# A change to a kernel

A Trainium2 kernel in raw Bass. Each change is traced through the code before it is run; then its result is given, and at the end why.

## The inputs

From the reference program:

~~~python
kernel_name = 'mk_conv_attn_hybrid_d2_conv_nhwc256_r2_506969'
~~~

The reference program's inputs, by name, type and shape:

~~~text
x: float32 [8, 32, 25, 128]
L0_conv_W_in: float32 [512, 128]
L0_conv_conv_w: float32 [256, 4]
L0_conv_conv_b: float32 [256]
L0_conv_W_xproj: float32 [48, 256]
L0_conv_W_dt: float32 [256, 16]
L0_conv_b_dt: float32 [256]
L0_conv_A_log: float32 [256, 16]
L0_conv_D_skip: float32 [256]
L0_conv_W_out: float32 [128, 256]
L0_conv_ln_w: float32 [128]
L1_attn_W: float32 [128, 384]
L1_attn_proj_w: float32 [128, 128]
L1_attn_proj_b: float32 [128]
L1_ffn_Wr: float32 [128, 8]
L1_ffn_br: float32 [8]
L1_ffn_W1: float32 [8, 128, 256]
L1_ffn_b1: float32 [8, 256]
L1_ffn_W2: float32 [8, 256, 128]
L1_ffn_b2: float32 [8, 128]
L1_ffn_gamma: float32 [128]
L1_ffn_beta: float32 [128]
~~~

## The kernel

This version passes the check below. Parts that the changes do not touch are left out, as marked.

~~~python
import concourse.bass as bass
from concourse import mybir
from contextlib import ExitStack
class Signal:
    def __init__(self, sem, per_turn, primed=0):
        self.sem = sem
        self.per_turn = per_turn
        self.primed = primed
    def at(self, turn, k):
        return turn * self.per_turn + k + self.primed
class Order:
    def __init__(self, sem, per_turn):
        self.sem = sem
# ... lines 14 to 19 left out
def mamba_attention_moe(nc, x, w_in_t, conv_w, conv_b, w_xp_t, w_dt_t, b_dt, a_log, d_skip, w_out_t,
# ... lines 21 to 28 left out
    TOK = T * J
    P = 128
    GROUP = C // 32
    DI = w_out_t.shape[0]
    NC_ = DI // P
# ... lines 34 to 41 left out
    TT = 100
    NT = TOK // TT
# ... lines 44 to 54 left out
    DT0 = 96
# ... lines 56 to 62 left out
    with ctx:
# ... lines 64 to 74 left out
        conv_w_sb = sb("conv_w_sb", [P, NC_, TAPS])
        conv_b_sb = sb("conv_b_sb", [P, NC_])
        w_xp_sb = sb("w_xp_sb", [P, NC_, P])
        w_dt_sb = sb("w_dt_sb", [P, DI])
        b_dt_sb = sb("b_dt_sb", [P, NC_])
        a_sb = sb("a_sb", [P, NC_ * NG, NSG])
        fold = sb("fold", [P, DG])
        d_skip_sb = sb("d_skip_sb", [P, NC_])
        w_out_sb = sb("w_out_sb", [P, NC_, C])
# ... lines 84 to 95 left out
        neg_half = sb("neg_half", [P, NT])
        x_mean = sb("x_mean", [P, B])
        def by_chunk(name):
            return sb(name, [P, NC_, TOK])
        x_tok = sb("x_tok", [TT, NT, C])
# ... lines 101 to 107 left out
        conv_acc, z_act, xc, dt_sb, sp_e, sp_l = map(by_chunk, ("conv_acc", "z_act", "xc", "dt_sb", "sp_e", "sp_l"))
        xd = sb("xd", [P, TOK])
# ... lines 110 to 117 left out
        x_sum = sb("x_sum", [TT, NT, C])
        rms_v = sb("rms_v", [TT, 3, NT])
# ... lines 120 to 122 left out
        sq = over(hst, NT * C, rows=TT, k=NT, c=C)
        a_raw = over(u_rep, NC_ * NG * NS, k=NC_ * NG, s=NS)
        a_own = over(dt_rep, NC_ * NG * NS, q=NC_ * NG * NSG, s=SG)
        own_state = sb("own_state", [P, SG])
        o_rms = sq
        def norm_tiles(name):
            return {k: sb(f"{name}_{k}", [TT, a, NT]) if k != "stats" else sb(f"{name}_{k}", [TT, NT, a])
# ... lines 130 to 132 left out
        t1 = sb("t1", [TT, NT, C])
        lnT = sb("lnT", [P, TOK])
        NGB = 6
        def g(i):
            last_two = (conv_acc[:, 0, :], conv_acc[:, 1, :]) if i < NSTEP // 2 else (dt_sb[:, 1, :], sp_l[:, 1, :])
            return (dt_sb[:, 0, :], sp_l[:, 0, :], xd[:, :], lnT[:, :], *last_two)[i % NGB]
# ... lines 139 to 144 left out
        ln1_tok = over(probs, NT * C, rows=TT, k=NT, c=C)
        x_norm = probs[0:TT, :, :].rearrange("p a b -> p (a b)")[:, NT * C:2 * NT * C].rearrange("p (k c) -> p k c", k=NT)
# ... lines 147 to 157 left out
        o_rec = sb("o_rec", [TT, NT * H])
        o_tok = sb("o_tok", [TT, H, NT, HD])
        oT = part_rest
        o_tok_v = o_tok[:, :, :, :].rearrange("p h i d -> p h (i d)")
        t2 = sb("t2", [TT, NT, C])
        f_tok = o_tok[:, :, :, :].rearrange("p h i d -> p (h i d)").rearrange("p (k c) -> p k c", k=NT)
# ... lines 164 to 168 left out
        w1_e = pair(conv_acc, TOPK * F, k=TOPK, f=F)
        w2_e = pair(dt_sb, TOPK * F, k=TOPK, a=FC, c=C)
        w2_s = pair(xc, TOPK * F, k=TOPK, a=FC, c=C)
        lnf_tok = over(dt_rep, NT * C, rows=TT, k=NT, c=C)
        fT_e = [u_rep[:, z, :] for z in range(2)]
        hidden = [[t[:, i, :] for t in tiles for i in range(2)] for tiles in ((dA, hst), (z_act, sp_e))]
        f_e = pair(probs, NT * C, rows=TT, k=NT, c=C)
        t2_e = [over(t, NT * C, rows=TT, k=NT, c=C) for t in (b_rep, c_rep)]
# ... lines 177 to 190 left out
        def wide(b):
            return PS[:, b * BANK:b * BANK + TOK]
        dbu = wide(2)
# ... lines 194 to 200 left out
        dt_dram = nc.dram_tensor("dt_dram", (NC_, P, TOK), f32).ap()
        u_dram = nc.dram_tensor("u_dram", (NC_, P, TOK), f32).ap()
        b_dram = nc.dram_tensor("b_dram", (NS, TOK), f32).ap()
        c_dram = nc.dram_tensor("c_dram", (NS, TOK), f32).ap()
        t2_dram = nc.dram_tensor("t2_dram", (B, TT, NT * C), f32).ap()
        f_dram = nc.dram_tensor("f_dram", (B, TT, NT * C), f32).ap()
        fT_dram = nc.dram_tensor("fT_dram", (B, P, TOK), f32).ap()
        top_dram = nc.dram_tensor("top_dram", (B, TOPK), u32).ap()
        weights_in = sem("weights_in")
        weights_set = sem("weights_set")
        consts_pool = sem("consts_pool")
        consts_dve = sem("consts_dve")
        pads_set = sem("pads_set")
        a_exp = sem("a_exp")
        own_ready = sem("own_ready")
        a_ready = sem("a_ready")
        x_in = sig("x_in", 16)
        x_norm_in = sig("x_norm_in", 16)
        xT_up = sig("xT_up")
        chan_ready = sig("chan_ready")
        gmean_up = sig("gmean_up")
        gdev_ready = sig("gdev_ready")
        gvar_up = sig("gvar_up")
        gvar_ready = sig("gvar_ready")
        gstd_ready = sig("gstd_ready")
        xn_ready = sig("xn_ready")
        xz_up = sig("xz_up", 4)
        conv_done = sig("conv_done", 2)
        silu_done = sig("silu_done", 4)
        gn_tok_up = sig("gn_tok_up")
        xs_ready = freeing("xs_ready")
        xd_up = sig("xd_up")
        xd_ready = sig("xd_ready")
        bc_out = sig("bc_out", 32)
        dt_up = sig("dt_up", 2)
        dt_abs = sig("dt_abs", 2)
        dt_relu0 = sig("dt_relu0")
        dt_relu1 = sig("dt_relu1")
        sp_exp = sig("sp_exp", NC_)
        sp_ln = sig("sp_ln", NC_)
        dt_ready = sig("dt_ready", NC_)
# ... lines 242 to 248 stand in the diff
        UNIT_FROM, UNIT_TO = MAX_TO + 2, NSTEP - 2
        SUM_UP_AT = NSTEP // 2 + 2
        def step(i):
            rnd, gi = divmod(i, NG)
            ck, sg = divmod(rnd, NSG)
            return ck, sg, gi, rnd
        b_in = [sig(f"b_in{k}", 16 * NROUND // NBB) for k in range(NBB)]
        c_in = [sig(f"c_in{k}", 16 * NROUND // NBB) for k in range(NBB)]
        dt_in = [sig(f"dt_in{k}", 16 * NC_) for k in range(NG)]
        u_in = [sig(f"u_in{k}", 16 * NC_) for k in range(NG)]
        du_out = [sig(f"du_out{ck}", 32) for ck in range(NC_)]
        dbu_ready = sig("dbu_ready", NSTEP)
        dA_ready = sig("dA_ready", NSTEP)
        scan_done = sig("scan_done", NSTEP)
        g_ready = sig("g_ready", NSTEP)
        y_up = sig("y_up", NROUND)
        y_summed = sig("y_summed", NC_)
        y_ready = [sig(f"y_ready{k}") for k in range(NC_)]
        out_up = sig("out_up")
        rms_sq = sig("rms_sq")
        ms_ready = sig("ms_ready")
        rms_ready = sig("rms_ready")
        normed = sig("normed")
        ln1_var = sig("ln1_var")
        ln1_std = sig("ln1_std")
        ln1_ready = sig("ln1_ready")
        ln1T_up = sig("ln1T_up")
        ln1T_ready = sig("ln1T_ready")
        q_up = sig("q_up")
        k_up = sig("k_up")
        v_up = sig("v_up")
        qk_first = sig("qk_first", 2)
        qk_parts = sig("qk_parts", 2)
        v_copied = sig("v_copied")
# ... lines 283 to 381 left out
        def in_tj(ap):
            return ap.rearrange("p (t j) -> p j t", j=J)
        def by_jt(ap):
            return ap.rearrange("p (j t) -> p j t", j=J)
# ... lines 386 to 398 left out
        def _(sp):
# ... lines 400 to 409 left out
            for k in range(NC_ * NG):
                load(a_raw[:, k, :], a_log[k * DG:(k + 1) * DG, :].unsqueeze(1).to_broadcast([DG, SG, NS]))
            load(d_skip_sb[:, :], d_skip)
# ... lines 413 to 424 left out
            load(w_xp_sb[:, :, DT0:DT0 + RANK + NS], xp_v[:, :, 0:RANK + NS])
            load(w_dt_sb[DT0:DT0 + RANK, :], w_dt_t)
# ... lines 427 to 461 left out
            def front(n, m, f):
# ... lines 463 to 471 left out
                if f is not None:
                    sp.wait_ge(xd_ready.sem, xd_ready.at(f, 1))
                    sp.dma_start(b_dram, xd[DT0 + RANK:P, :]).then_inc(bc_out.sem, 16)
                    sp.dma_start(c_dram, xd[0:NS, :]).then_inc(bc_out.sem, 16)
# ... lines 476 to 563 left out
        def _(pool):
            nc.gpsimd.memset(w_xp_sb[:, :, :], 0.0)
            nc.gpsimd.memset(w_dt_sb[:, :], 0.0).then_inc(weights_set, 1)
# ... lines 567 to 614 left out
            def softplus_of_second_chunk(m):
                low, e, ln, dt = sp_e[:, 0, :], sp_e[:, 1, :], sp_l[:, 1, :], dt_sb[:, 1, :]
                pool.wait_ge(sp_exp.sem, sp_exp.at(m, NC_))
# ... lines 618 to 621 left out
                pool.wait_ge(sp_ln.sem, sp_ln.at(m, NC_))
                nc.gpsimd.tensor_tensor(dt, dt, ln, ALU.add).then_inc(dt_ready.sem, 1)
                pool.wait_ge(dt_ready.sem, dt_ready.at(m, NC_))
                nc.gpsimd.tensor_tensor(ln, dt, xc[:, 1, :], ALU.mult).then_inc(u_ready.sem, 1)
            def steps(n, m, f):
                for i in range(NSTEP):
                    if m is not None:
# ... lines 629 to 631 left out
                        if i == 2:
                            pool.wait_ge(dt_up.sem, dt_up.at(m, NC_))
                        if n is not None and i == 3:
                            pool.wait_ge(v_up.sem, v_up.at(n, 1))
                        if n is not None and i == 4:
                            pool.wait_ge(out_up.sem, out_up.at(n, 1))
# ... lines 638 to 648 left out
                        if i == SUM_UP_AT + 2:
                            pool.wait_ge(y_summed.sem, y_summed.at(m, 1))
                            nc.gpsimd.tensor_tensor(in_tj(conv_acc[:, 0, :]), by_jt(xc[:, 0, :]), by_jt(z_act[:, 0, :]),
                                                    ALU.mult).then_inc(y_ready[0].sem, 1)
            turns(lambda: None, norm, front, steps, lambda n: None)
            with nc.gpsimd.Fori(0, B // 2) as n:
                for z in range(2):
                    pool.wait_ge(lnf_var[z].sem, lnf_var[z].at(n, 1))
                    rsqrt(norm1["r"][:, 1, :], norm1["r"][:, 0, :]).then_inc(lnf_std[z].sem, 1)
                    fin = fin_e[z][:, :, :]
                    pool.wait_ge(lnf_ready[z].sem, lnf_ready[z].at(n, 1))
                    nc.gpsimd.tensor_tensor(fin, lnf_tok, beta_sb[:, :].unsqueeze(1).to_broadcast([TT, NT, C]),
                                            ALU.add).then_inc(lnf_read[z].sem, 1)
                    pool.wait_ge(lnf_read[z].sem, lnf_read[z].at(n, 1))
                    pool.wait_ge(e_t2_in[z].sem, e_t2_in[z].at(n, 16))
                    nc.gpsimd.tensor_tensor(fin, fin, t2_e[z], ALU.add).then_inc(fin_ready[z].sem, 1)
                    pool.wait_ge(fin_ready[z].sem, fin_ready[z].at(n, 1))
                    pool.dma_start(out_v[bass.ds(n * 2 + z, 1)].rearrange("o p k c -> (o p) k c"), fin).then_inc(out_stored[z].sem, 16)
                for z in range(2):
                    pool.wait_ge(out_stored[z].sem, out_stored[z].at(n, 16))
        @block.scalar
        def _(act):
            act.wait_ge(weights_in, NW[0])
            nc.scalar.activation(a_raw, a_raw, ACT.Exp).then_inc(a_exp, 1)
            def norm(f):
                pass
            def in_jt(ap):
                return ap.rearrange("p (j t) -> p t j", j=J)
            def by_tj(ap):
                return ap.rearrange("p (t j) -> p t j", j=J)
            def norm_apply(tiles, src, dst):
                for k in range(NT):
                    last = nc.scalar.activation(dst[:, k, :], src[:, k, :], ACT.Identity, scale=tiles["r"][:, 1, k:k + 1],
                                                bias=tiles["r"][:, 0, k:k + 1])
                return last
# ... lines 684 to 695 stand in the diff
                if n is not None:
                    act.wait_ge(oT_up.sem, oT_up.at(n, 1))
                    nc.scalar.copy(oT[:, :].rearrange("p (a t) -> p a t", a=2), halves(4)).then_inc(oT_ready.sem, 1)
                if f is not None:
                    silu_x(0)
                if n is not None:
                    act.wait_ge(proj_up.sem, proj_up.at(n, 1))
# ... lines 703 to 710 stand in the diff
                if m is not None:
                    act.wait_ge(out_up.sem, out_up.at(m, 1))
                    for k in range(NT):
# ... lines 714 to 724 stand in the diff
                    nc.scalar.copy(x_sum[:, :, :], tokens(6)).then_inc(xs_ready.sem, 1)
                if m is None and f is not None:
                    exp_of(f, 1)
                    ln_of(f, 1)
                    act.wait_ge(a_ready, 1)
# ... lines 730 to 736 stand in the diff
                nc.scalar.activation(sp_e[:, ck, :], sp_e[:, ck, :], ACT.Exp, scale=-1.0).then_inc(sp_exp.sem, 1)
            def ln_of(f, ck):
                act.wait_ge(sp_exp.sem, sp_exp.at(f, ck + 1))
                nc.scalar.activation(sp_l[:, ck, :], sp_e[:, ck, :], ACT.Ln, bias=1.0).then_inc(sp_ln.sem, 1)
            def apply_norm2(n):
                act.wait_ge(ln2_std.sem, ln2_std.at(n, 1))
                norm_apply(norm2, t2, f_tok).then_inc(ln2_ready.sem, 1)
            def copy_fT(n):
                act.wait_ge(fT_up.sem, fT_up.at(n, 1))
                nc.scalar.activation(fT.rearrange("p (a t) -> p a t", a=2), halves(4), ACT.Copy,
                                     accum_out=x_mean[:, n:n + 1]).then_inc(fT_ready.sem, 1)
            def last(n):
                apply_norm2(n)
                copy_fT(n)
            def decay(m, i):
                ck, sg, gi, rnd = step(i)
                if sg == 0:
                    act.wait_ge(dt_in[gi].sem, dt_in[gi].at(m, 16 * (ck + 1)))
                if i >= NDA:
                    act.wait_ge(scan_done.sem, scan_done.at(m, i - NDA + 1))
                nc.scalar.activation(dA[:, i % NDA, :].rearrange("p (j t) -> p j t", t=T)[:, :, 1:T],
                                     dt_rep[:, gi, :].rearrange("p (j t) -> p j t", t=T)[:, :, 1:T],
                                     ACT.Exp, scale=a_sb[:, ck * NG + gi, sg:sg + 1]).then_inc(dA_ready.sem, 1)
            def steps(n, m, f):
                for i in range(NSTEP):
                    if n is not None and i == 0:
                        act.wait_ge(ln1T_up.sem, ln1T_up.at(n, 1))
                        if m is not None:
                            act.wait_ge(u_ready.sem, u_ready.at(m, 1))
                        nc.scalar.copy(lnT[:, :].rearrange("p (a t) -> p a t", a=2), halves(6)).then_inc(ln1T_ready.sem, 1)
                    if m is not None and i == 0:
                        for k in range(1, NDA):
                            decay(m, k)
                    if m is not None and NDA <= i + 1 < NSTEP:
                        decay(m, i + 1)
                    if n is not None:
                        if i == LOW_AT:
                            act.wait_ge(q_up.sem, q_up.at(n, 1))
                            nc.scalar.copy(q_part[:, 0, :], wide(4)).then_inc(qk_first.sem, 1)
# ... lines 776 to 778 left out
                            nc.scalar.copy(k_part[:, 0, :], wide(6)).then_inc(qk_first.sem, 1)
                        if n > 0 and i == LOW_AT + 1:
# ... lines 781 to 785 left out
                        if i == LOW_AT + 2:
# ... lines 787 to 812 left out
            with nc.scalar.Fori(0, B // 2) as n:
                for z in range(2):
                    act.wait_ge(e_w1_in[z].sem, e_w1_in[z].at(n, e_w1_in[z].per_turn))
                    act.wait_ge(y_e_up[z].sem, y_e_up[z].at(n, 0))
                    for i in range(TOPK * FC):
                        k, fc = divmod(i, FC)
                        act.wait_ge(h_up[z].sem, h_up[z].at(n, i + 1))
                        nc.scalar.activation(hidden[z][i], wide(2 * (i % 2)), ACT.Gelu, bias=b1_e[z][:, k, fc:fc + 1]).then_inc(h_ready[z].sem, 1)
# ... lines 821 to 826 left out
        def _(dve):
# ... lines 828 to 837 left out
            def norm_stats(then, tiles, src, eps):
                stats, mv, r = tiles["stats"], tiles["mv"], tiles["r"]
                for k in range(NT):
# ... lines 841 to 849 left out
                return nc.vector.tensor_tensor(r[:, 0, :], mv[:, 2, :], mv[:, 1, :], ALU.add)
            def norm_apply(tiles, src, dst):
                for k in range(NT):
                    last = nc.vector.tensor_scalar(dst[:, k, :], src[:, k, :], tiles["mv"][:, 0, k:k + 1],
                                                   tiles["r"][:, 1, k:k + 1], ALU.add, ALU.mult)
                return last
            def gthen(f):
                return lambda ins: dve_order_g.after(dve, f, ins)
            def group_stats(f):
                dve.wait_ge(xT_up.sem, xT_up.at(f, 1))
                nc.vector.bn_stats(chan_stats[:, 0, :], bank(0, HALF))
                nc.vector.bn_stats(chan_stats[:, 1, :], bank(1, HALF)).then_inc(chan_ready.sem, 1)
            def group_mean(f):
                then = gthen(f)
                dve_order_g.count = 0
                dve.wait_ge(gmean_up.sem, gmean_up.at(f, 1))
                then(nc.vector.reduce_sum(grp[:, 1:2], gsum(0), X))
                then(nc.vector.tensor_scalar(grp[:, 0:1], grp[:, 1:2], 1.0 / NPART, None, ALU.mult))
                then(nc.vector.tensor_scalar(part_dev[:, :], part_mean, grp[:, 0:1], None, ALU.subtract))
                then(nc.vector.tensor_tensor(part_dev[:, :], part_dev[:, :], part_dev[:, :], ALU.mult))
                nc.vector.scalar_tensor_tensor(part_dev[:, :], part_m2, float(NPART) / TOK, part_dev[:, :],
                                               ALU.mult, ALU.add).then_inc(gdev_ready.sem, 1)
            def group_var(f):
                then = gthen(f)
                dve.wait_ge(gvar_up.sem, gvar_up.at(f, 1))
                then(nc.vector.reduce_sum(grp[:, 2:3], gsum(1), X))
                nc.vector.tensor_scalar(grp[:, 3:4], grp[:, 2:3], 1.0 / NPART, 1e-5, ALU.mult, ALU.add).then_inc(gvar_ready.sem, 1)
            def group_apply(f):
                dve.wait_ge(gstd_ready.sem, gstd_ready.at(f, 1))
                nc.vector.tensor_scalar(xnT[:, :].rearrange("p (a t) -> p a t", a=2), halves(0), grp[:, 0:1], grp[:, 4:5],
                                        ALU.subtract, ALU.mult).then_inc(xn_ready.sem, 1)
            def norm(f):
                group_stats(f)
                group_mean(f)
                group_var(f)
# ... lines 885 to 891 stand in the diff
                dve_order_t.count = 0
                dve_order_p.count = 0
                def fthen(ins):
                    dve_order_f.after(dve, f, ins)
                def tthen(ins):
                    dve_order_t.after(dve, m, ins)
                def pthen(ins):
                    dve_order_p.after(dve, n, ins)
                def convolve(ck):
                    dve.wait_ge(xz_up.sem, xz_up.at(f, ck + 1))
                    src = wide((2, 6)[ck])
                    fthen(nc.vector.tensor_scalar(sp_e[:, ck, :], src, conv_w_sb[:, ck, TAPS - 1:TAPS],
                                                  conv_b_sb[:, ck:ck + 1], ALU.mult, ALU.add))
                    for back in range(1, TAPS):
                        ins = nc.vector.scalar_tensor_tensor(
                            sp_e[:, ck, back * J:], src[:, 0:TOK - back * J],
                            conv_w_sb[:, ck, TAPS - 1 - back:TAPS - back], sp_e[:, ck, back * J:], ALU.mult, ALU.add)
                        if back < TAPS - 1:
                            fthen(ins)
                    ins.then_inc(conv_done.sem, 1)
                def sthen(ins):
                    dve_order_s.after(dve, f, ins)
                def low_part(ck, then):
                    dve.wait_ge(sp_exp.sem, sp_exp.at(f, ck + 1))
                    then(nc.vector.tensor_scalar(lnT[:, :], sp_e[:, ck, :], 1.0, 1.0, ALU.add, ALU.subtract))
                    then(nc.vector.tensor_tensor(lnT[:, :], sp_e[:, ck, :], lnT[:, :], ALU.subtract))
                    relu = (dt_relu0, dt_relu1)[ck]
                    dve.wait_ge(relu.sem, relu.at(f, 1))
                    then(nc.vector.tensor_tensor(dt_sb[:, ck, :], dt_sb[:, ck, :], lnT[:, :], ALU.add))
                def dt_and_u(ck):
                    dve.wait_ge(sp_ln.sem, sp_ln.at(f, ck + 1))
                    nc.vector.tensor_tensor(dt_sb[:, ck, :], dt_sb[:, ck, :], sp_l[:, ck, :], ALU.add).then_inc(dt_ready.sem, 1)
                    dve.wait_ge(dt_ready.sem, dt_ready.at(f, ck + 1))
                    nc.vector.tensor_tensor(sp_l[:, ck, :], dt_sb[:, ck, :], xc[:, ck, :], ALU.mult).then_inc(u_ready.sem, 1)
                if n is not None:
                    dve.wait_ge(oTok_up.sem, oTok_up.at(n, 1))
                    for b in range(4):
                        src = PS[0:TT, (4 + b) * BANK:(5 + b) * BANK].rearrange("p (k d) -> p k d", d=32)
                        last = nc.vector.reciprocal(o_rec[:, 16 * b:16 * (b + 1)], src[:, :, HD])
                    pthen(last)
                    for b in range(4):
                        src = PS[0:TT, (4 + b) * BANK:(5 + b) * BANK].rearrange("p (k d) -> p k d", d=32)
                        rec = o_rec[:, 16 * b:16 * (b + 1)].unsqueeze(2).to_broadcast([TT, 16, HD])
                        last = nc.vector.tensor_tensor(o_tok[:, :, 2 * b:2 * b + 2, :].rearrange("p h i d -> p i h d"),
                                                       src[:, :, 0:HD].rearrange("p (i h) d -> p i h d", h=H),
                                                       rec.rearrange("p (i h) d -> p i h d", h=H), ALU.mult)
# ... lines 938 to 949 stand in the diff
                    nc.vector.tensor_tensor(t2[:, :, :], t1[:, :, :], tokens(6), ALU.add).then_inc(t2_ready.sem, 1)
                    dve.wait_ge(t2_ready.sem, t2_ready.at(n, 1))
                    norm_stats(pthen, norm2, t2, 1e-5).then_inc(ln2_var.sem, 1)
                if f is not None:
                    dve.wait_ge(dt_abs.sem, dt_abs.at(f, 1))
                    nc.vector.tensor_scalar(dt_sb[:, 0, :], wide(2), b_dt_sb[:, 0:1], 0.0, ALU.add, ALU.max).then_inc(dt_relu0.sem, 1)
                    low_part(0, fthen)
                    dt_and_u(0)
                if m is not None:
                    dve.wait_ge(rms_sq.sem, rms_sq.at(m, 1))
                    nc.vector.tensor_scalar(rms_v[:, 1, :], rms_v[:, 0, :], 1.0 / C, 1e-6, ALU.mult, ALU.add).then_inc(ms_ready.sem, 1)
                if m is not None:
                    dve.wait_ge(rms_ready.sem, rms_ready.at(m, 1))
                    for k in range(NT):
                        last = nc.vector.scalar_tensor_tensor(o_rms[:, k, :], tokens(4)[:, k, :], rms_v[:, 2, k:k + 1], ln_w_sb[:, :],
                                                              ALU.mult, ALU.mult)
                    last.then_inc(normed.sem, 1)
                    dve.wait_ge(normed.sem, normed.at(m, 1))
                    dve.wait_ge(t2_ready.sem, t2_ready.at(m, 0))
                    dve.wait_ge(xs_ready.sem, xs_ready.at(m, 1))
                    tthen(nc.vector.tensor_tensor(t1[:, :, :], x_sum[:, :, :], o_rms, ALU.add))
                    norm_stats(tthen, norm1, t1, 1e-5).then_inc(ln1_var.sem, 1)
                if m is None and f is not None:
                    low_part(1, sthen)
                    dt_and_u(1)
                if m is None and f is not None:
                    dve.wait_ge(own_ready, 1)
                    dve.wait_ge(a_exp, 1)
                    nc.vector.tensor_tensor(a_own, a_raw.rearrange("p k (g s) -> p (k g) s", s=SG),
                                            own_state[:, :].unsqueeze(1).to_broadcast([P, NC_ * NG * NSG, SG]), ALU.mult).then_inc(own_ready, 1)
                    dve.wait_ge(own_ready, 2)
                    nc.vector.tensor_reduce(a_sb[:, :, :].rearrange("p k g -> p (k g)"), a_own, axis=X, op=ALU.add).then_inc(own_ready, 1)
                    dve.wait_ge(own_ready, 3)
                    nc.vector.tensor_scalar(a_sb[:, :, :], a_sb[:, :, :], -1.0, None, ALU.mult).then_inc(a_ready, 1)
                if f is not None and sample(f + 1) is not None:
                    group_stats(f + 1)
                    group_mean(f + 1)
                assert n is None or dve_order_p.count == dve_order_p.per_turn, dve_order_p.count
                assert m is None or dve_order_t.count == dve_order_t.per_turn, dve_order_t.count
                assert f is None or dve_order_f.count == dve_order_f.per_turn, dve_order_f.count
            def steps(n, m, f):
                dve_order_a.count = 0
                def athen(ins):
                    dve_order_a.after(dve, n, ins)
                def low_parts(i):
                    part, b = ((q_part, 4), (k_part, 6))[i]
                    dve.wait_ge(qk_first.sem, qk_first.at(n, i + 1))
                    athen(nc.vector.tensor_tensor(part_rest[:, :], wide(b), part[:, 0, :], ALU.subtract))
                    athen(nc.vector.tensor_copy(part[:, 1, :], part_rest[:, :]))
                    nc.vector.tensor_tensor(part[:, 2, :], part_rest[:, :], part[:, 1, :], ALU.subtract).then_inc(qk_parts.sem, 1)
                    dve.wait_ge(qk_parts.sem, qk_parts.at(n, i + 1))
                def negate_keys(half):
                    dve.wait_ge(stacks_in[half].sem, stacks_in[half].at(n, 16 * NSTK))
                    nc.vector.tensor_scalar(k_neg[:, 4 * half:4 * half + 4, :], k_stack[0:KST, 4 * half:4 * half + 4, 0:HALF],
                                            -1.0, None, ALU.mult).then_inc(k_neg_ready.sem, 1)
                for i in range(NSTEP):
                    if n is not None and i == MAX_FROM:
                        negate_keys(0)
                    if m is not None:
                        ck, sg, gi, rnd = step(i)
                        k = rnd % NBB
                        if sg == 0:
# ... lines 1012 to 1019 stand in the diff
                        dve.wait_ge(dA_ready.sem, dA_ready.at(m, i + 1))
                        if i >= 2:
                            dve.wait_ge(g_ready.sem, g_ready.at(m, i - 1))
                        dve.wait_ge(dbu_ready.sem, dbu_ready.at(m, i + 1))
                        nc.vector.tensor_tensor_scan(hst[:, i % 2, :], dA[:, i % NDA, :], dbu, 0.0,
                                                     ALU.mult, ALU.add).then_inc(scan_done.sem, 1)
                        if i == SUM_UP_AT:
                            dve.wait_ge(y_up.sem, y_up.at(m, NSG))
                            sum_up(0).then_inc(y_summed.sem, 1)
                    if f is not None and i == 0:
                        group_var(f)
                    if f is not None and i == 1:
                        group_apply(f)
                    if n is not None:
                        if i == LOW_AT:
                            low_parts(0)
                            low_parts(1)
                        for j in max_share(i):
                            _, _, found = max_item(j)
                            if j == PER_ACC - 2:
                                negate_keys(1)
                            dve.wait_ge(relu_ready.sem, relu_ready.at(n, j + 1))
                            dve.wait_ge(smax_up.sem, smax_up.at(n, j + 1))
                            dve.sem_inc(tile_seen.sem, 1)
                            nc.vector.tensor_tensor_reduce(probs[:, j % NPROB, :], bank(4 + 2 * (j % 2), HALF),
                                                           probs[:, j % NPROB, :], 1.0, LOWEST, ALU.add, ALU.max,
                                                           found).then_inc(smax_read.sem, 1)
                        if i == MAX_TO - 1:
                            dve.wait_ge(smax_read.sem, smax_read.at(n, NMAX))
                            athen(nc.vector.tensor_tensor(q_max[:, NST - 1, :].rearrange("p (a i) -> p a i", i=4),
                                                          q_max_last[:, :].unsqueeze(2).to_broadcast([P, 2, 4]),
                                                          strip_of[:, :].unsqueeze(1).to_broadcast([P, 2, 4]), ALU.mult))
                            athen(nc.vector.tensor_scalar(q_max_rest[:, :, :], q_max[:, :, :], -1.0, None, ALU.mult))
                            athen(nc.vector.tensor_copy(q_max_parts[:, :, 0, :], q_max_rest[:, :, :]))
# ... lines 1054 to 1104 left out
            def residual(bt):
# ... lines 1106 to 1111 left out
                ethen(nc.vector.tensor_tensor(f_e[z], f_e[z], b2_s[z][:, :].unsqueeze(1).to_broadcast([TT, NT, C]), ALU.add))
            residual(0)
            for bt in range(B):
# ... lines 1115 to 1124 left out
                nc.vector.tensor_tensor(lnf_tok, lnf_tok, gamma_sb[:, :].unsqueeze(1).to_broadcast([TT, NT, C]),
# ... lines 1126 to 1128 left out
        def _(pe):
            pe.wait_ge(consts_pool, 1)
            def channel_major(src, b):
                for k in range(NT):
# ... lines 1133 to 1135 left out
            def over_spans(b, lhsT, rhs, start=True, stop=True):
                for at, width in SPANS:
                    last = nc.tensor.matmul(PS[:, b * BANK + at:b * BANK + at + width], lhsT, rhs[:, at:at + width],
                                            start=start, stop=stop)
                return last
            def sum_states(m, rnd):
                ck, sg = divmod(rnd, NSG)
                pe.wait_ge(g_ready.sem, g_ready.at(m, (rnd + 1) * NG))
                if sg == 0 and ck > 0:
                    pe.wait_ge(y_summed.sem, y_summed.at(m, ck))
# ... lines 1146 to 1163 left out
            def norm(f):
                group_transpose(f)
                group_mean(f)
                group_var(f)
                pe.wait_ge(weights_in, NW[0])
            def project_in(b, e):
                return over_spans(b, w_in_sb[:, e * P:(e + 1) * P], xnT)
            def front(n, m, f):
                def out_project(tiles):
                    for k in tiles:
                        for ck in range(NC_):
                            last = nc.tensor.matmul(PS[0:TT, 4 * BANK + k * C:4 * BANK + (k + 1) * C], conv_acc[:, ck, k * TT:(k + 1) * TT],
                                                    w_out_sb[:, ck, :], start=(ck == 0), stop=(ck == NC_ - 1))
                    return last
                def x_project(ck):
                    for at, width in SPANS:
                        last = nc.tensor.matmul(PS[:, 2 * BANK + at:2 * BANK + at + width], w_xp_sb[:, ck, :],
                                                xc[:, ck, at:at + width], start=(ck == 0), stop=(ck == NC_ - 1))
                    return last
                if f is not None:
                    pe.wait_ge(xn_ready.sem, xn_ready.at(f, 1))
                    if m is not None:
                        pe.wait_ge(scan_done.sem, scan_done.at(m, NSTEP))
                    project_in(2, 0).then_inc(xz_up.sem, 1)
                if m is not None:
                    sum_states(m, NROUND - 1)
                if n is not None:
                    pe.wait_ge(o_tok_ready.sem, o_tok_ready.at(n, 1))
                if f is not None:
                    if m is not None:
                        pe.wait_ge(xs_ready.sem, xs_ready.at(m, 1))
                    project_in(6, 1).then_inc(xz_up.sem, 1)
                if n is not None:
                    channel_major(o_tok_v, 4).then_inc(oT_up.sem, 1)
# ... lines 1198 to 1203 stand in the diff
                if n is not None:
                    pe.wait_ge(att_ready.sem, att_ready.at(n, 1))
                    for k in range(NT):
                        last = nc.tensor.transpose(PS[0:TT, 6 * BANK + k * C:6 * BANK + (k + 1) * C], oT[:, k * TT:(k + 1) * TT], ident[:, :])
                    last.then_inc(attT_up.sem, 1)
# ... lines 1209 to 1227 stand in the diff
                    for k in range(NT):
                        o = PS[0:TT, 6 * BANK + k * C:6 * BANK + (k + 1) * C]
# ... lines 1230 to 1238 stand in the diff
                    group_transpose(f + 1)
                    group_mean(f + 1)
                    group_var(f + 1)
            def feature_major(n):
                pe.wait_ge(ln2_ready.sem, ln2_ready.at(n, 1))
                channel_major(f_tok, 4).then_inc(fT_up.sem, 1)
            def steps(n, m, f):
                def max_scores(j):
                    def queries(j):
                        kt, strips, _ = max_item(j)
                        for at, rows, h in strips:
                            yield slice(at, at + rows), h, q_stack[0:KST, h, kt * P:kt * P + rows]
                    if j == 0:
                        pe.wait_ge(v_copied.sem, v_copied.at(n, 1))
                        pe.wait_ge(qk_parts.sem, qk_parts.at(n, 2))
                        if n > 0:
                            pe.wait_ge(fT_ready.sem, fT_ready.at(n - 1, 1))
                    for k in ([0, 1] if j == 0 else [j + 1] if j + 1 < NMAX else []):
                        if k % PER_ACC == 0:
                            pe.wait_ge(k_neg_ready.sem, k_neg_ready.at(n, k // PER_ACC + 1))
                        if k >= 2:
                            pe.wait_ge(relu_ready.sem, relu_ready.at(n, k - 1))
                        for strip, h, q in queries(k):
                            nc.tensor.matmul(bank(5 + 2 * (k % 2), HALF)[strip], q, k_stack[0:KST, h, HALF:TOK], start=True, stop=False)
                            last = nc.tensor.matmul(bank(5 + 2 * (k % 2), HALF)[strip], q, k_neg[:, h, :], start=False, stop=True)
                        last.then_inc(diff_up.sem, 1)
                    if j >= 2:
                        pe.wait_ge(smax_read.sem, smax_read.at(n, j - 1))
                    for strip, h, q in queries(j):
                        last = nc.tensor.matmul(bank(4 + 2 * (j % 2), HALF)[strip], q, k_stack[0:KST, h, 0:HALF], start=True, stop=True)
                    last.then_inc(smax_up.sem, 1)
                def four_times_v(group):
                    acc, first = divmod(group, NST - 1)
                    pe.wait_ge(probs_ready.sem, probs_ready.at(n, units_of(group)[-1] + 1))
                    if acc and first == 0:
# ... lines 1274 to 1294 left out
                if n is not None:
# ... lines 1296 to 1300 left out
                    over_spans(4, w_qkv_sb[:, 0:C], lnT).then_inc(q_up.sem, 1)
                    over_spans(6, w_qkv_sb[:, C:2 * C], lnT).then_inc(k_up.sem, 1)
                    pe.wait_ge(qk_parts.sem, qk_parts.at(n, 1))
                    for k, (at, rows) in enumerate(ST):
                        for strip in range(0, P, rows):
                            last = nc.tensor.matmul(PS[strip:strip + rows, 4 * BANK + k * C:4 * BANK + (k + 1) * C], lnT[:, at:at + rows],
# ... lines 1307 to 1315 left out
                for i in range(NSTEP):
                    if n is not None:
# ... lines 1318 to 1331 left out
                        if i == UNIT_TO + 1:
                            pe.wait_ge(o_copied.sem, o_copied.at(n, 4))
                            for k in range(NT):
                                for gr in range(2):
                                    o = 4 * BANK + k * 2 * P + gr * P
                                    last = nc.tensor.transpose(PS[0:TT, o:o + P], o_raw[:, gr, k:TOK:NT], ident[:, :])
# ... lines 1338 to 1354 left out
            def first_layer(bt):
                n, z = divmod(bt, 2)
                pe.wait_ge(e_w1_in[z].sem, e_w1_in[z].at(n, e_w1_in[z].per_turn))
                for i in range(TOPK * FC):
# ... lines 1359 to 1364 left out
                    over_spans(2 * (i % 2), w1_e[z][:, k, fc * P:(fc + 1) * P], fT_e[z]).then_inc(h_up[z].sem, 1)
            def second_layer(bt):
# ... lines 1367 to 1370 left out
                for kt in range(NT):
# ... lines 1372 to 1408 left out
~~~

## The check

Each version is built for the chip and then run in the instruction-level simulator with its race detector on. The run must end, and the outputs must be finite and agree with the reference within bounds. A version can fail by a data race, a semaphore race, a deadlock, NaN or inf, wrong values, a read of memory that it has not written, or a refusal by the build. The simulator fills memory that was never written with NaN and refuses most reads of bytes that still belong to an earlier tile.

## Change 1, to the kernel above

~~~diff
--- before.py
+++ after.py
@@ -242,7 +242,7 @@
         u_ready = sig("u_ready", NC_)
         NSTEP = NC_ * NSG * NG
         NROUND = NC_ * NSG
-        LOW_AT = 1
+        LOW_AT = 2
         LN_AT = LOW_AT + 3
         FT_AT = LOW_AT + 4
         MAX_FROM, MAX_TO = 7, 9
@@ -684,12 +684,17 @@
             def front(n, m, f):
                 def silu_x(ck):
                     if m is not None:
-                        act.wait_ge(y_ready[ck].sem, y_ready[ck].at(m, 1))
+                        if ck == 0:
+                            act.wait_ge(y_ready[0].sem, y_ready[0].at(m, 1))
+                        else:
+                            act.wait_ge(y_summed.sem, y_summed.at(m, NC_))
                     act.wait_ge(conv_done.sem, conv_done.at(f, ck + 1))
                     nc.scalar.activation(in_jt(xc[:, ck, :]), by_tj(sp_e[:, ck, :]), ACT.Silu).then_inc(silu_done.sem, 1)
                 def silu_z(ck):
+                    if m is not None:
+                        act.wait_ge(y_ready[ck].sem, y_ready[ck].at(m, 1))
                     act.wait_ge(xz_up.sem, xz_up.at(f, NC_ + ck + 1))
-                    nc.scalar.activation(in_jt(z_act[:, ck, :]), by_tj(wide(2 * ck)), ACT.Silu).then_inc(silu_done.sem, 1)
+                    nc.scalar.activation(in_jt(z_act[:, ck, :]), by_tj(wide(0)), ACT.Silu).then_inc(silu_done.sem, 1)
                 def absolute(ck):
                     act.wait_ge(dt_up.sem, dt_up.at(f, ck + 1))
                     nc.scalar.activation(sp_e[:, ck, :], wide(2 * (1 - ck)), ACT.Abs, bias=b_dt_sb[:, ck:ck + 1]).then_inc(dt_abs.sem, 1)
@@ -703,8 +708,10 @@
                     nc.scalar.activation(oT[:, :], wide(4), ACT.Relu, bias=proj_b_sb[:, 0:1]).then_inc(att_ready.sem, 1)
                 if f is not None:
                     silu_x(1)
+                    silu_z(0)
                     act.wait_ge(xd_up.sem, xd_up.at(f, 1))
                     nc.scalar.copy(xd[:, :], wide(2)).then_inc(xd_ready.sem, 1)
+                    silu_z(1)
                     absolute(0)
                     exp_of(f, 0)
                     ln_of(f, 0)
@@ -714,11 +721,11 @@
                         last = nc.scalar.activation(sq[:, k, :], tokens(4)[:, k, :], ACT.Square, accum_out=rms_v[:, 0, k:k + 1])
                     last.then_inc(rms_sq.sem, 1)
                 if f is not None:
-                    silu_z(0)
-                    silu_z(1)
                     absolute(1)
                     act.wait_ge(dt_abs.sem, dt_abs.at(f, 2))
                     nc.scalar.activation(dt_sb[:, 1, :], wide(0), ACT.Relu, bias=b_dt_sb[:, 1:2]).then_inc(dt_relu1.sem, 1)
+                    if m is not None:
+                        decay(f, 0)
                     act.wait_ge(gn_tok_up.sem, gn_tok_up.at(f, 1))
                     if m is not None:
                         act.wait_ge(ln1_var.sem, ln1_var.at(m, 1))
@@ -730,7 +737,7 @@
                 if m is not None:
                     act.wait_ge(ln1_std.sem, ln1_std.at(m, 1))
                     norm_apply(norm1, t1, ln1_tok).then_inc(ln1_ready.sem, 1)
-                if f is not None:
+                if m is None and f is not None:
                     decay(f, 0)
             def exp_of(f, ck):
                 act.wait_ge(dt_abs.sem, dt_abs.at(f, ck + 1))
@@ -885,7 +892,7 @@
                 group_apply(f)
                 dve.wait_ge(weights_in, NW[0])
             def sum_up(ck):
-                return nc.vector.scalar_tensor_tensor(xc[:, ck, :], xc[:, ck, :], d_skip_sb[:, ck:ck + 1], wide(0),
+                return nc.vector.scalar_tensor_tensor((xc[:, 0, :], lnT[:, :])[ck], xc[:, ck, :], d_skip_sb[:, ck:ck + 1], wide(0),
                                                       ALU.mult, ALU.add)
             def front(n, m, f):
                 dve_order_f.count = 0
@@ -938,12 +945,14 @@
                     last.then_inc(o_tok_ready.sem, 1)
                 if f is not None:
                     convolve(0)
-                    convolve(1)
                 if m is not None:
                     dve.wait_ge(y_up.sem, y_up.at(m, NROUND))
                     sum_up(1).then_inc(y_summed.sem, 1)
+                if f is not None:
+                    convolve(1)
+                if m is not None:
                     dve.wait_ge(y_summed.sem, y_summed.at(m, NC_))
-                    nc.vector.tensor_tensor(in_tj(conv_acc[:, 1, :]), by_jt(xc[:, 1, :]), by_jt(z_act[:, 1, :]),
+                    nc.vector.tensor_tensor(in_tj(conv_acc[:, 1, :]), by_jt(lnT[:, :]), by_jt(z_act[:, 1, :]),
                                             ALU.mult).then_inc(y_ready[1].sem, 1)
                 if n is not None:
                     dve.wait_ge(attT_up.sem, attT_up.at(n, 1))
@@ -1012,8 +1021,6 @@
                             dve.wait_ge(u_in[gi].sem, u_in[gi].at(m, 16 * (ck + 1)))
                         if gi == 0:
                             dve.wait_ge(b_in[k].sem, b_in[k].at(m, 16 * (rnd // NBB + 1)))
-                        if i == 0:
-                            dve.wait_ge(silu_done.sem, silu_done.at(m, 2 * NC_))
                         if i >= 1:
                             dve.wait_ge(scan_done.sem, scan_done.at(m, i))
                         nc.vector.tensor_tensor(dbu, u_rep[:, gi, :], b_rep[:, k, :], ALU.mult).then_inc(dbu_ready.sem, 1)
@@ -1198,6 +1205,9 @@
                     pe.wait_ge(oT_ready.sem, oT_ready.at(n, 1))
                     over_spans(4, proj_w_sb[:, :], oT).then_inc(proj_up.sem, 1)
                 if f is not None:
+                    if m is not None:
+                        pe.wait_ge(y_summed.sem, y_summed.at(m, NC_))
+                    project_in(0, 2).then_inc(xz_up.sem, 1)
                     pe.wait_ge(silu_done.sem, silu_done.at(f, 1))
                     x_project(0)
                     pe.wait_ge(conv_done.sem, conv_done.at(f, 2))
@@ -1209,19 +1219,15 @@
                 if f is not None:
                     pe.wait_ge(silu_done.sem, silu_done.at(f, 2))
                     x_project(1).then_inc(xd_up.sem, 1)
+                    pe.wait_ge(silu_done.sem, silu_done.at(f, NC_ + 1))
+                    project_in(0, 3).then_inc(xz_up.sem, 1)
+                    pe.wait_ge(xd_ready.sem, xd_ready.at(f, 1))
+                    over_spans(2, w_dt_sb[DT0:P, 0:P], xd[DT0:P, :]).then_inc(dt_up.sem, 1)
                 if m is not None:
                     for ck in range(NC_):
                         pe.wait_ge(y_ready[ck].sem, y_ready[ck].at(m, 1))
-                    out_project(range(NT // 2))
+                    out_project(range(NT)).then_inc(out_up.sem, 1)
                 if f is not None:
-                    pe.wait_ge(xd_ready.sem, xd_ready.at(f, 1))
-                    over_spans(2, w_dt_sb[DT0:P, 0:P], xd[DT0:P, :]).then_inc(dt_up.sem, 1)
-                if m is not None:
-                    out_project(range(NT // 2, NT)).then_inc(out_up.sem, 1)
-                if f is not None:
-                    if m is not None:
-                        pe.wait_ge(y_summed.sem, y_summed.at(m, NC_))
-                    project_in(0, 2).then_inc(xz_up.sem, 1)
                     if n is not None:
                         pe.wait_ge(t2_ready.sem, t2_ready.at(n, 1))
                     pe.wait_ge(x_in.sem, x_in.at(f, 16))
@@ -1230,9 +1236,7 @@
                         nc.tensor.matmul(o, xnT[:, k * TT:(k + 1) * TT], ident[:, :], start=True, stop=False)
                         last = nc.tensor.matmul(o, ident[0:TT, 0:TT], x_tok[:, k, :], start=False, stop=True)
                     last.then_inc(gn_tok_up.sem, 1)
-                    pe.wait_ge(dt_relu0.sem, dt_relu0.at(f, 1))
-                    project_in(2, 3).then_inc(xz_up.sem, 1)
-                    pe.wait_ge(silu_done.sem, silu_done.at(f, NC_ + 1))
+                    pe.wait_ge(silu_done.sem, silu_done.at(f, 2 * NC_))
                     over_spans(0, w_dt_sb[DT0:P, P:2 * P], xd[DT0:P, :]).then_inc(dt_up.sem, 1)
                 if f is not None and sample(f + 1) is not None:
                     pe.wait_ge(dt_relu1.sem, dt_relu1.at(f, 1))
~~~

### Trace

1. The diff, hunk by hunk.
- `LOW_AT` goes from 1 to 2, so `LN_AT` becomes 5 and `FT_AT` 6. `MAX_FROM` stays 7.
- ACT `silu_x(1)` waits on `y_summed` 2 instead of `y_ready[1]`. `silu_z(ck)` waits on `y_ready[ck]` and always reads `wide(0)` (banks 0 and 1).
- ACT: `silu_z(0)` moves before the `xd` copy and `silu_z(1)` after it. For `m` present, `decay(f, 0)` moves before the `gn_tok_up` wait.
- DVE: `sum_up(1)` writes `lnT`, moves before `convolve(1)`, and the gating multiply reads `lnT`.
- DVE `steps` loses the `silu_done` wait of 2*NC_.
- PE: `project_in(0, 2)` moves early, `project_in(0, 3)` replaces `project_in(2, 3)`, `out_project` becomes one piece, and the second dt matmul waits for `silu_done` 4.

2. Counter values. ACT increments `silu_done` for x0, x1, z0, z1, giving 1 to 4 as before. PE increments `xz_up` for (2,0), (6,1), (0,2), (0,3), also 1 to 4. `silu_z(0)` waits for 3 and `silu_z(1)` for 4. PE alone increments `dt_up`, 1 for bank 2 and 2 for bank 0. `absolute(ck)` reads `wide(2 * (1 - ck))`, which agrees. No count moves.

3. Banks 0 and 1. Does `project_in(0, 2)` overwrite the scan output of `m`? PE first waits `y_summed.at(m, NC_)`, incremented by `sum_up(1)`, the last reader. In the first turn there is no `m`. `group_apply` reads `halves(0)`, and PE has waited `xn_ready`. Next, `project_in(0, 3)` waits `silu_done` 3, so `silu_z(0)` has finished. The dt matmul into bank 0 waits `silu_done` 4, so `silu_z(1)` has finished. `group_transpose(f + 1)` waits `dt_relu1`, and that Relu itself follows a wait on `dt_abs` 2. Each reader is released before its successor writes.

4. Banks 2 and 3. `x_project(0)` waits `silu_done` 1, which follows `conv_done` 1. The dt matmul into bank 2 waits `xd_ready`, after the ACT copy. Its readers are `absolute(0)` and the DVE `dt_relu0` instruction, which waits `dt_abs` 1. The old `project_in(2, 3)` needed the removed `dt_relu0` wait; nothing on PE now writes bank 2 after the dt matmul in this front. The next writer is `dbu` on DVE. Its ACT reader is covered by `dt_abs` 1, and its own reader by `low_part(0)`, which waits `relu.sem`. The removed `silu_done` wait protected `silu_z(1)` reading bank 2, and that read is gone.

5. Did the removed wait also order `z_act` for later readers? Pool reads `z_act[:, 0, :]` after `y_summed` 1. The chain is: PE waits `silu_done` 4, increments `dt_up` 2, `absolute(1)` waits on it, `dt_abs` 2 feeds `exp_of(f, 1)`, which increments `sp_exp` 2. Pool waits `sp_exp.at(m, NC_)` in `softplus_of_second_chunk`, and DVE waits it in the first turn's `low_part(1)`, before `y_summed`. DVE's read of `z_act[:, 1, :]` comes later still, after `u_in` of the second chunk, which descends from `u_ready` 2. Both reads stay ordered through semaphores.

6. Is `lnT` free when `sum_up(1)` writes it? It is `g(i)` for `i % 6 == 3`, read by PE in `sum_states`. DVE waits `y_up.at(m, NROUND)` before the write, so every state sum has completed. The q, k and v matmuls read the attention contents before that, because Pool at `i == 3` waits `v_up`. The multiply waits `y_summed` 2, so read after write on DVE is guarded. This matters because the Trainium skill's VectorE page says the DRAIN after each DVE op does not make a same-engine read after write safe.

7. Can `low_part(0)` overwrite `lnT` before the multiply has read it? It follows `dt_abs` 1. `absolute(0)` follows `silu_z(1)` on ACT, which waits `y_ready[1]`, the multiply's own increment. The Trainium skill gives ScalarE a strict FIFO queue, and the wait blocks that queue. In a drain turn with no `f`, the next writer is the ACT copy into `lnT`. It follows `out_up`, and PE waits both `y_ready` values before `out_project`. Closed in both cases.

8. `xc` and `z_act`. `silu_x(1)` overwrites `xc[:, 1, :]` after `y_summed` 2. `sum_up(1)` has read it by then and the multiply no longer does. `silu_x(0)` keeps `y_ready[0]`, needed because Pool still multiplies `xc[:, 0, :]`. `silu_z(ck)` waits `y_ready[ck]`, so both gating reads of the old `z_act` are complete. `by_jt(lnT[:, :])` has the same [P, TOK] token order as `xc`. `sum_up` still has one PSUM tensor input and its output is fp32 SBUF, so it is legal.

9. Is there a cycle in the front? PE issues `project_in(2, 0)`, the last state sum, `project_in(6, 1)`, `oT`, proj, then waits `y_summed` 2. DVE reaches that after `convolve(0)` (`xz_up` 1) and `y_up`, both already issued by PE. `convolve(1)` needs `xz_up` 2, also issued. The projection Relu needs `proj_up`, and its `oT_ready` was signalled earlier on ACT. ACT then does `silu_x(1)` and `silu_z(0)`, using `conv_done` 2 and `xz_up` 3. PE's `x_project(1)` needs `silu_done` 2, the following projection needs 3, and the dt matmul needs `xd_ready`. ACT's copy needs only `xd_up`. ACT's `silu_z(1)` needs `xz_up` 4 and `y_ready[1]`; the latter precedes DVE's `attT_up` wait. No edge points backwards.

10. The later part. PE's `out_project` needs `y_ready` 0 and 1. The residual matmul into bank 6 needs `t2_ready(n)`, which DVE gives before its `dt_abs` wait. ACT squares after `out_up`, then `absolute(1)` waits `dt_up` 2, which PE issues after `silu_done` 4. All of these are available. Bank 4 was released by `att_ready` for a present `n`.

11. `decay(f, 0)` earlier: does `dt_in[0]` need later ACT work? Its data comes from `dt_and_u(0)`, and DVE has `sp_ln` 1 and `dt_relu0` by then. The DVE wait on `rms_sq` comes after `dt_and_u(0)` and ACT has already issued the squares. The DMA-issuing lines are left out, so their extra waits cannot be traced. `dA` slot 0 was last read by the scan of `m`; `scan_done` NSTEP gates PE before `xz_up` 1, hence before `conv_done` and ACT here. The first turn keeps the old place after `a_ready`. `dA_ready` remains 1 for step 0.

12. `LOW_AT` = 2. Pool at `i == 3` waits `v_up`. PE's v matmul waits `qk_parts` 1, given by DVE `low_parts(0)` after scan 2. Scan 2 waits `g_ready` 1, the product of step 0, not step 3. DVE at step 3 needs `g_ready` 2, and step 5 first needs the product of step 3. `FT_AT` = 6 stays ahead of `MAX_FROM` = 7, and `max_scores(0)` waits `fT_ready` for `n > 0`. No cycle in the printed part.

13. `xnT` has its last PE reads in the residual matmuls, before `group_transpose(f + 1)` and `group_var(f + 1)`; `group_apply` waits `gstd_ready` behind those. `sp_e[:, 1, :]` is overwritten by `absolute(1)` after `silu_done` 2 has passed through PE. Both are ordered.

14. No fault appears in the printed lines. The riskiest new access is the temporary use of `lnT` in `sum_up(1)`, closed by `dve.wait_ge(y_up.sem, y_up.at(m, NROUND))` before it and by the `y_ready[1]` wait in `silu_z(1)` after it. The remaining doubt is the unseen DMA issue order behind the earlier `decay(f, 0)`. The forecast is a pass.

Verdict before the run: it passes the check (chance of passing: 86 in 100).

### Result

The version passed the check. It also gave the right result on a Trainium2 chip.

## Why change 1 passed

A near version failed with a data race:

~~~text
RaceCondition: Single-core race (core 0)
WRITE(z_act) without proper synchronization with prior op READ(z_act) which is DVE instruction #123, but this WRITE is only synchronized with DVE instructions through #122.
Prior Instruction I-7258 : DVE TensorTensor wait:S[y_summed]>=2 out=[dt.float32@conv_acc_set+800:[[1600, 128], [1, 25], [25, 32]]] in=[dt.float32@lnT_set:[[800, 128], [1, 800]], dt.float32@z_act_set+800:[[1600, 128], [1, 800]]] op=AluOpType.mult  update:S[y_ready1]++1
[cut]
~~~

From that version to this one:

~~~diff
--- before.py
+++ after.py
@@ -687,8 +687,11 @@
                         if ck == 0:
                             act.wait_ge(y_ready[0].sem, y_ready[0].at(m, 1))
-                        act.wait_ge(y_summed.sem, y_summed.at(m, NC_))
+                        else:
+                            act.wait_ge(y_summed.sem, y_summed.at(m, NC_))
                     act.wait_ge(conv_done.sem, conv_done.at(f, ck + 1))
                     nc.scalar.activation(in_jt(xc[:, ck, :]), by_tj(sp_e[:, ck, :]), ACT.Silu).then_inc(silu_done.sem, 1)
                 def silu_z(ck):
+                    if m is not None:
+                        act.wait_ge(y_ready[ck].sem, y_ready[ck].at(m, 1))
                     act.wait_ge(xz_up.sem, xz_up.at(f, NC_ + ck + 1))
                     nc.scalar.activation(in_jt(z_act[:, ck, :]), by_tj(wide(0)), ACT.Silu).then_inc(silu_done.sem, 1)
~~~

The easiest place to break was the reuse of `z_act`. The old `silu_x(1)` waited on `y_ready[1]`, which also protected the later `silu_z(1)`. Change 1 gives `silu_x(1)` the earlier `y_summed` 2, enough for `xc[:, 1, :]` because the multiply now reads `lnT`. That multiply still reads `z_act[:, 1, :]`.

The new line in `silu_z`, `act.wait_ge(y_ready[ck].sem, y_ready[ck].at(m, 1))`, restores the order: the multiply itself increments `y_ready[1]`.

The near version lacks this line. Its message names the DVE multiply, #123, as the unsynchronized reader of `z_act` and says the write is ordered only through #122. The writer is likely the Silu of `silu_z(1)`. #122 is likely the last instruction of `convolve(1)`, seen through `conv_done` 2, since the multiply comes next on DVE. `y_summed` 2 comes from `sum_up(1)`, also before the multiply.

The rule, from the code and the message, is that when another engine overwrites a buffer, the write must be ordered after the buffer's last reader, here by a wait that this reader satisfies; a wait met by an earlier DVE instruction does not cover it. The other altered line only removes the `y_summed` 2 wait from `silu_x(0)`. The `y_ready[0]` wait stays there and covers Pool's reads of chunk 0.

The trace in hindsight. The forecast was right. Step 8 decided it: it names the `y_ready[ck]` wait as what completes both gating reads of the old `z_act`. Step 7 uses the same wait for `lnT`. Step 14 ranks `lnT` as the riskiest access, while the near version broke at `z_act`.



Step 5 rested on the left-out call site of `softplus_of_second_chunk`, and step 11 on left-out DMA issue lines. The pass shows no race or deadlock there in the simulator; the chip run, reported separately, gave the right result.

To carry over. When a wait is replaced by an earlier one because its own instruction no longer needs the old order, list the later instructions on that engine which relied on it, and check that each overwrite still waits for the last reader of its buffer.
